# A change to a kernel

A Trainium2 kernel in raw Bass. Each change is traced through the code before it is run; then its result is given, and at the end why.

## The inputs

From the reference program:

~~~python
kernel_name = 'mk_perceiver_d2_seqx_r8_3d9806'
~~~

The reference program's inputs, by name, type and shape:

~~~text
x: float32 [32, 32, 128]
ctx_1024: float32 [32, 257, 128]
L0_attn_Wk: float32 [128, 128]
L0_attn_Wv: float32 [128, 128]
L0_attn_Wr: float32 [128, 128]
L0_attn_Wo: float32 [128, 128]
L0_attn_time_decay: float32 [128]
L0_attn_time_first: float32 [128]
L0_attn_time_mix_key: float32 [128]
L0_attn_time_mix_value: float32 [128]
L0_attn_time_mix_receptance: float32 [128]
L0_ffn_shared_up: float32 [512, 128]
L0_ffn_shared_gate: float32 [512, 128]
L0_ffn_shared_down: float32 [128, 512]
L0_ffn_routed_up: float32 [7, 512, 128]
L0_ffn_routed_gate: float32 [7, 512, 128]
L0_ffn_routed_down: float32 [7, 128, 512]
L0_ffn_router_w: float32 [7, 128]
L1_xattn_w1: float32 [128, 512]
L1_xattn_b1: float32 [512]
L1_xattn_w2: float32 [512, 128]
L1_xattn_b2: float32 [128]
L1_xattn_g1: float32 [128]
L1_xattn_beta1: float32 [128]
L1_xattn_g2: float32 [128]
L1_xattn_beta2: float32 [128]
L1_xattn_g3: float32 [128]
L1_xattn_beta3: float32 [128]
L1_attn_Wq: float32 [128, 128]
L1_attn_bq: float32 [128]
L1_attn_Wk: float32 [128, 128]
L1_attn_bk: float32 [128]
L1_attn_Wv: float32 [128, 128]
L1_attn_bv: float32 [128]
L1_attn_Wo: float32 [128, 128]
L1_attn_bo: float32 [128]
L1_attn_Whel: float32 [16, 64, 8]
L1_attn_bhel: float32 [16, 64]
L1_ffn_gate: float32 [128, 16]
L1_ffn_W1: float32 [16, 128, 256]
L1_ffn_b1: float32 [16, 256]
L1_ffn_W2: float32 [16, 256, 128]
L1_ffn_b2: float32 [16, 128]
~~~

## The kernel

This version passes the check below. Parts that the changes do not touch are left out, as marked.

~~~python
import math
from contextlib import ExitStack
import concourse.bass as bass
from concourse import mybir
F32 = mybir.dt.float32
F32R = mybir.dt.float32r
BF16 = mybir.dt.bfloat16
I32 = mybir.dt.int32
ALU = mybir.AluOpType
ACT = mybir.ActivationFunctionType
AX = mybir.AxisListType
P = 128
NSEQ, T, D = 32, 32, 128
NT = NSEQ * T // P
HT = NT // 2
HN = HT * P
# ... lines 17 to 20 left out
NE0, FF0, TOP0 = 8, 512, 2
NE1, FF1, TOP1 = 16, 256, 3
FFD = 512
NH, HD, HP = 16, 8, 32
# ... lines 25 to 28 left out
VECS = [("tmk", 1), ("tmv", 1), ("tmr", 1), ("td", 1), ("tf", 1), ("db1", FFD // P), ("bqE", 2), ("bkE", 2), ("bqD", 4), ("bkD", 4),
        ("b1m", NE1 * FF1 // P)]
MATS = [("Wk", D), ("Wv", D), ("Wr", D), ("Wo", D), ("router", NE0 - 1), ("dw1", FFD), ("dw2", FFD),
# ... lines 32 to 36 left out
def offsets(table):
    at, out = 0, {}
# ... lines 39 to 42 left out
VEC_AT, VEC_W = offsets(VECS)
MAT_AT, MAT_W = offsets(MATS)
ROW_AT, ROW_W = offsets(ROWS)
CON_AT, CON_W = offsets(CONSTS)
def build(nc, d):
    with ExitStack() as ctx:
        def sb(name, shape, dt=F32):
            return ctx.enter_context(nc.sbuf_tensor(name, shape, dt))
        def sem(name):
            return ctx.enter_context(nc.semaphore(name))
        turn = [ctx.enter_context(nc.psum_tensor(f"turn{k}", [P, 512], F32)) for k in range(2)]
        pair = [ctx.enter_context(nc.psum_tensor(f"pair{k}", [P, 2, 512], F32)) for k in range(3)]
        bank = [turn[k][:, :] for k in range(2)] + [pair[k][:, j, :] for k in range(3) for j in range(2)]
        vec = sb("vec", [P, VEC_W])
        mat = sb("mat", [P, MAT_W])
        row = sb("row", [P, ROW_W])
# ... lines 59 to 65 left out
        Y = sb("Y", [P, NT, D])
        Y2b = sb("Y2b", [P, NT * D + 8])
        Y2 = Y2b[:, 0:NT * D].rearrange("p (t h) -> p t h", t=NT)
        YT = sb("YT", [P, NT * P])
        st = sb("st", [P, NT, 6])
        mv = sb("mv", [P, NT, 2])
        ve, ry, rt = sb("ve", [P, NT]), sb("ry", [P, NT]), sb("rt", [P, NT])
# ... lines 73 to 78 stand in the diff
        arena_r = sb("arena_r", [P, NSEQ * (S + 2 * D)], F32R)
        zT = arena[:, 0:NSEQ * S].rearrange("p (b s) -> p b s", s=S)
        z = arena[:, NSEQ * S:NSEQ * (S + 2 * D)].rearrange("p (b c h) -> p b c h", c=2, h=D)
        zkey = sb("zkey", [P, NT, D])
        pkey = sb("pkey", [P, NT])
        work = sb("work", [P, 18 * HN + 8])
        W0C, W1C = 3 * FF0, 2 * 2 * FF1
# ... lines 86 to 90 left out
        wraw = sb("wraw", [P, W0C])
        wh = [sb(f"wh{k}", [P, W0C], F32R) for k in range(2)]
        wl = [sb(f"wl{k}", [P, W0C], F32R) for k in range(2)]
        xch = [sb(f"xch{k}", [P, HN], F32R) for k in range(2)]
        xcl = [sb(f"xcl{k}", [P, HN], F32R) for k in range(2)]
        ph = [sb(f"ph{k}", [P, HN], F32R) for k in range(2)]
        pl = [sb(f"pl{k}", [P, HN], F32R) for k in range(2)]
        def slot(k, n=1):
            return work[:, k * HN:(k + n) * HN]
        def vcol(name, k=0, n=1):
            return vec[:, VEC_AT[name][0] + k:VEC_AT[name][0] + k + n]
        def mcol(name, k=0, n=None):
            a, w = MAT_AT[name]
            return mat[:, a + k:a + k + (w if n is None else n)]
        def rcol(name):
            return row[:, ROW_AT[name][0]:ROW_AT[name][0] + D]
        def ccol(name):
            return con[:, CON_AT[name][0]:CON_AT[name][0] + CON_AT[name][1]]
        def half(buf, h):
            return buf[:, h * HT:(h + 1) * HT, :].rearrange("p t h -> p (t h)")
        def yt(h):
            return YT[:, h * HN:(h + 1) * HN]
        def blk(ap, i):
            return ap[:, i * P:(i + 1) * P]
        ident = ccol("ident")
# ... lines 116 to 125 left out
        mix_w = lambda s, g: work[:, 13 * HN + (3 * s + g) * D:13 * HN + (3 * s + g + 1) * D]
        act_out = [slot(1), slot(2)]
        moe_copy = lambda h: slot(5 + h)
        g3f = work[0:3 * NE1, 7 * HN:9 * HN]
        sprob, spT, smask = (lambda h: slot(11 + h)), (lambda h: slot(13 + h)), (lambda h: slot(15 + h))
        hid = lambda h: slot(4 * h, 4)
# ... lines 132 to 140 stand in the diff
        oT = lambda h: slot(16)
        hsum, hm = (lambda u: hstat[:, 16 * (u % 2):16 * (u % 2) + 16]), hstat[:, 32:48]
# ... lines 143 to 160 stand in the diff
        zT_loaded, z_loaded = ([sem(f"{n}_loaded{t}") for t in range(NT)] for n in ("zT", "z"))
        rw_loaded = sem("rw_loaded")
        dve_step, act_step, pool_step = sem("dve_step"), sem("act_step"), sem("pool_step")
        const_ready = sem("const_ready")
        eps_ready, n_var, n_inv = sem("eps_ready"), sem("n_var"), sem("n_inv")
        tok_ready = sem("tok_ready")
        tr_done = sem("tr_done")
        feat_ready = sem("feat_ready")
        y_hi, y_lo, y_lo2 = sem("y_hi"), sem("y_lo"), sem("y_lo2")
        c_scores, c_max, c_probs, c_key, c_ptr, c_pT, c_out, c_x = (
            sem("c_" + n) for n in ("scores", "max", "probs", "key", "ptr", "pT", "out", "x"))
        k_turned, k_seq, k_spread, k_key = (sem("k_" + n) for n in ("turned", "seq", "spread", "key"))
        r_decay = sem("r_decay")
        r_omt, r_w, r_kvr, r_er, r_arg, r_relu, r_exp, r_rw, r_out = (
            sem("r_" + n) for n in ("omt", "w", "kvr", "er", "arg", "relu", "exp", "rw", "out"))
        m_logits, m_shift, m_exp, m_parts, m_gT, m_g3, m_gf = (
            sem("m_" + n) for n in ("logits", "shift", "exp", "parts", "gT", "g3", "gf"))
        LOGITS, MIXED_OUT = [bank[0], bank[6]], [bank[2], bank[6]]
# ... lines 179 to 187 stand in the diff
            "wload", "whi", "wsplit", "gbc", "xcm", "xch", "xcp", "gate", "mm", "act", "mul", "hi", "prod", "down",
            "copied", "back", "x")} for k in range(2)]
        stored = sem("stored")
# ... lines 191 to 201 left out
        WC = FF0
        WCH0, WCH1 = W0C // WC, W1C // WC
# ... lines 204 to 215 left out
        def _(sp):
            xv = d["x"].rearrange("(t p) h -> p t h", p=P)
            sp.dma_start(X[:, :, :], xv).then_inc(x_loaded, 16)
            sp.dma_start(con[:, :], d["con"]).then_inc(con_loaded, 16)
            sp.dma_start(zlast[:, :], d["zlast"].rearrange("s t h -> s (t h)")).then_inc(zl_loaded, 16)
            for t in range(NT):
                sp.dma_start(zT[:, SPT * t:SPT * t + SPT, :], d["zT"][t]).then_inc(zT_loaded[t], 16)
                sp.dma_start(z[:, SPT * t:SPT * t + SPT, :, :], d["z"][t]).then_inc(z_loaded[t], 16)
            sp.dma_start(vec[:, :], d["vec"]).then_inc(rw_loaded, 16)
# ... lines 225 to 238 stand in the diff
                with sp.Fori(1, n) as e:
                    sp.wait_ge(m["wsplit"], (WCH0, WCH1)[k] * e)
                    sp.dma_start(wraw[:, 0:cols], w[bass.ds(e, 1), :, :].rearrange("e p n -> p (e n)"))\
                        .then_inc(m["wload"], 16)
            ov = d["out"].rearrange("(t p) h -> p t h", p=P)
            for h in range(2):
                sp.wait_ge(moe[1]["x"], h + 1)
                sp.dma_start(ov[:, h * HT:(h + 1) * HT, :], X[:, h * HT:(h + 1) * HT, :]).then_inc(stored, 16)
            sp.wait_ge(stored, 32)
        @block.tensor
        def _(pe):
            turns = [0]
            def turn4(src):
                n = turns[0]
                turns[0] += 1
                pe.wait_ge(tok_ready, n + 1)
                if n >= 2:
                    pe.wait_ge(feat_ready, n - 1)
                for i in range(HT):
                    last = pe.transpose(blk(bank[n % 2], i), src(i), ident)
                last.then_inc(tr_done, 1)
                return n + 1
            def mm3(out, ah, al, bh, bl, start, stop):
                pe.matmul(out, ah, bh, start=start, stop=False)
                pe.matmul(out, ah, bl, start=False, stop=False)
                return pe.matmul(out, al, bh, start=False, stop=stop)
# ... lines 265 to 324 left out
            def moe0():
# ... lines 326 to 333 left out
                def gate(i, q):
                    k, h, f = STEPS0[q % len(STEPS0)]
                    pe.wait_ge(m["act"], len(STEPS0) * i + q + FREE0["act"])
                    a, cols = slice(f * P, (f + 1) * P), slice(h * HN, (h + 1) * HN)
# ... lines 338 to 343 left out
                def shared_value(q):
                    cols = slice(STEPS0[q][1] * HN, (STEPS0[q][1] + 1) * HN)
# ... lines 346 to 395 left out
            def moe1():
# ... lines 397 to 405 left out
                def up(i, q):
                    k, h, f = STEPS1[q % len(STEPS1)]
                    base = len(STEPS1) * i
                    cols = slice(h * HN, (h + 1) * HN)
# ... lines 410 to 515 left out
            for h in range(2):
# ... lines 517 to 519 left out
                for f in range(FFD // P):
# ... lines 521 to 525 left out
                    pe.matmul(bank[2 + u % 2], blk(mcol("dw1"), f), yt(h), start=True, stop=True).then_inc(f_h, 1)
                pe.wait_ge(f_relu, (h + 1) * (FFD // P))
                pe.wait_ge(c_pT, 2 * NT)
                for i in range(HT):
                    for f in range(FFD // P):
# ... lines 531 to 577 stand in the diff
                    pe.wait_ge(h_norm, 4 * u + 4)
                    pe.wait_ge(h_dq, u + 1)
                    pe.wait_ge(h_dk, u + 1)
                if 2 * u + p == 0:
                    pe.wait_ge(h_vb, HT)
                if 2 * u + p >= 1:
                    pe.wait_ge(h_sxa, 2 * u + p)
                    pe.wait_ge(h_sxd, 2 * u + p)
# ... lines 586 to 600 stand in the diff
                    pe.wait_ge(feat_ready, 17)
                for i in range(HT):
                    last = pe.transpose(blk(bank[0], i), blk(ex(u), i), ident)
                last.then_inc(h_et, 1)
            def weigh_values(u):
# ... lines 606 to 616 stand in the diff
                    last = pe.matmul(blk(bank[1], i), blk(ets(u), i), blk(vb(h * HT + i), g), start=True, stop=True)
                last.then_inc(h_pv, 1)
            def values(t, b):
                by_slot = mcol("WvT").rearrange("p (g s x) -> p s g x", g=4, s=4)
                for s in range(4):
                    for j in range(SPT):
                        c = (t * SPT + j) * T
                        last = pe.matmul(b[32 * s:32 * s + 32, 32 * j:32 * j + 32], YT[:, c:c + T], by_slot[:, s],
                                         start=True, stop=True)
                last.then_inc(h_v, 1)
            def turn_results(h):
                if h == 0:
                    pe.wait_ge(h_ets, 5)
                turn4(lambda i: Y[:, h * HT + i, :])
            def project_out(h):
                if h == 0:
                    pe.wait_ge(h_o, 5)
                pe.wait_ge(feat_ready, 17 + h)
                for i in range(HT):
# ... lines 636 to 687 stand in the diff
                if h == 1:
                    pe.wait_ge(h_x, 2)
                n = turn4(lambda i: Y[:, h * HT + i, :])
                pe.wait_ge(feat_ready, n)
# ... lines 692 to 694 left out
        def _(act):
            count = {"turn": 0, "step": 0, "norm": 0}
            def step(ins):
                count["step"] += 1
                ins.then_inc(act_step, 1)
                act.wait_ge(act_step, count["step"])
            def copy_turned(dst):
                n = count["turn"]
                count["turn"] += 1
                act.wait_ge(tr_done, n + 1)
                act.activation(dst, bank[n % 2], ACT.Copy).then_inc(feat_ready, 1)
# ... lines 706 to 715 left out
            def weights_hi(m, load, k, c, free):
# ... lines 717 to 719 left out
                cols = slice(c * WC, (c + 1) * WC)
                act.activation(wh[k][:, cols], wraw[:, cols], ACT.Copy).then_inc(m["whi"], 1)
            scale = float(D) ** -0.5
# ... lines 723 to 810 left out
            for h in range(2):
                act.wait_ge(a_masked, h + 1)
                for i in range(HT):
                    t = h * HT + i
                    last = act.activation(blk(sprob(h), i), blk(smask(h), i), ACT.Exp, bias=nmx[:, t:t + 1],
                                          scale=scale, accum_out=ssum[:, t:t + 1])
# ... lines 817 to 830 left out
            for h in range(2):
                copy_turned(yt(h))
                act.wait_ge(c_key, 2 * NT)
                for f in range(FFD // P):
                    u = h * (FFD // P) + f
                    act.wait_ge(f_h, u + 1)
                    act.activation(hid(h)[:, f * HN:(f + 1) * HN], bank[2 + u % 2], ACT.Relu,
                                   bias=vcol("db1", f)).then_inc(f_relu, 1)
                    if f == 0:
                        inverse_std(1 - h)
            def squares(m):
                if m >= 2:
                    act.wait_ge(h_n2, m - 1)
                for j in range(2):
                    n = 2 * m + j
                    act.wait_ge(h_hel, n + 1)
                    act.activation(sq(m)[:, j * HN:(j + 1) * HN], bank[2 + n % 4], ACT.Square).then_inc(h_sq, 1)
            def inverse(m):
                act.wait_ge(h_n2, m + 1)
                step(act.activation(n2(m), n2(m), ACT.Ln, scale=float(2 ** 20), bias=lntiny[:, :]))
                act.activation(n2(m), n2(m), ACT.Exp, scale=-0.5, bias=(cq, ck)[m % 2][:, :]).then_inc(h_inv, 1)
            def extract(u, p):
                act.wait_ge(h_s, 2 * u + p + 1)
                if u >= 2:
                    act.wait_ge(h_exp, u - 1)
                for j in (2, 3):
# ... lines 857 to 894 stand in the diff
                        act.wait_ge(h_pv, u - 3)
                    act.activation(ets(u - 2), bank[0], ACT.Copy).then_inc(h_ets, 1)
                if u < len(HEL):
# ... lines 898 to 913 stand in the diff
            round_turned(0)
            m = moe[1]
            act.sem_inc(m["act"], FREE1["act"])
            inverse_std(1)
            copy_turned(yt(1))
# ... lines 919 to 921 left out
            def relu(i, q):
# ... lines 923 to 928 left out
                at = 4 * NF1 * i + (VEC_AT["b1m"][0] + q // (2 * NF1) * NF1 + f)
# ... lines 930 to 949 left out
        def _(pool):
            pool.memset(zerob[:, :], 0.0)
            pool.memset(cq[:, :], LN2 * 10 + math.log(QF))
# ... lines 953 to 958 stand in the diff
            pool.tensor_copy(selb[:, :], con[:, CON_AT["sel0"][0]:CON_AT["sel1"][0] + CON_AT["sel1"][1]])\
                .then_inc(pool_step, 1)
            pool.wait_ge(pool_step, 1)
            pool.memset(omt[:, :], 1.0).then_inc(r_omt, 1)
# ... lines 963 to 969 stand in the diff
                c = slice(h * HN, (h + 1) * HN)
                pool.tensor_tensor(yTl[:, c], YT[:, c], yTh[:, c].bitcast(F32), ALU.subtract).then_inc(y_lo, 1)
            def weights_lo(m, nch, load, k):
                for c in range(nch):
                    cols = slice(c * WC, (c + 1) * WC)
                    pool.wait_ge(m["whi"], nch * load + c + 1)
                    pool.tensor_tensor(wl[k][:, cols], wraw[:, cols], wh[k][:, cols].bitcast(F32), ALU.subtract)\
                        .then_inc(m["wsplit"], 1)
            def pool_body0(i, last):
                weights_lo(moe[0], WCH0, 2 * i + 1, 1)
                if not last:
                    weights_lo(moe[0], WCH0, 2 * i + 2, 0)
            weights_lo(moe[0], WCH0, 0, 0)
            y_rest(0, 1)
# ... lines 984 to 1005 stand in the diff
                    pool.wait_ge(h_norm, 2 * m - 2)
                s4 = sq(m).rearrange("p (j c m) -> p j c m", j=2, c=2)
                pool.tensor_tensor(n2(m).rearrange("p (j m) -> p j m", j=2), s4[:, :, 0], s4[:, :, 1], ALU.add)\
                    .then_inc(h_n2, 1)
            def pair_hi(src, k, c):
                cols = slice(c * WC, (c + 1) * WC)
                own_wait(pool)
                pool.tensor_copy(wh[1 - k][:, cols], src[:, cols]).then_inc(moe[1]["whi"], 1)
            def pair_lo(src, load, k, c):
                cols = slice(c * WC, (c + 1) * WC)
                pool.wait_ge(moe[1]["whi"], WCH1 * load + c + 1)
# ... lines 1017 to 1025 stand in the diff
                    pair_hi(first_pair, 0, m - 7)
                if m in (9, 10):
                    pair_lo(first_pair, 0, 0, m - 9)
            def split_pair(load, k, free):
                pool.wait_ge(moe[1]["wload"], 16 * load + 16)
                pool.wait_ge(moe[1]["down"], free)
# ... lines 1032 to 1043 left out
        def _(dve):
            count = {"step": 0, "norm": 0}
            def step(ins):
                count["step"] += 1
                ins.then_inc(dve_step, 1)
                dve.wait_ge(dve_step, count["step"])
# ... lines 1050 to 1152 left out
            def routing_parts(w, call, meanwhile=None):
# ... lines 1154 to 1162 left out
                for h in range(2):
                    dve.wait_ge(m_gT, 2 * call + h + 1)
                    src = GATES_T[call][h][0:3 * w, 0:HN]
                    c = slice(h * HN, (h + 1) * HN)
                    dve.tensor_copy(g3b[0:3 * w, c], src).then_inc(m_g3, 1)
            def add_experts(m, h):
                dve.wait_ge(m["back"], h + 1)
# ... lines 1170 to 1175 stand in the diff
                if t == 5:
                    dve.wait_ge(c_x, HT)
                    var[0] = statistics((0,), X)
                if t == NT:
                    normal((0,), X, Y, var[0])
# ... lines 1181 to 1306 left out
            def other_norms(t):
                if t == 0:
                    norm1(1, var[1])
                if t == 6:
                    dve.wait_ge(c_x, NT + HT)
# ... lines 1312 to 1333 stand in the diff
                return statistics((h,), Y2)
            def decoder_end(h, n):
# ... lines 1336 to 1360 stand in the diff
                    dve.wait_ge(h_exp, u - 1)
                for j in (0, 1):
                    rows = slice(T * j, T * j + T)
                    last = dve.tensor_copy(own_scores(u, p, rows), own_banks(rows))
                last.then_inc(h_sxd, 1)
            def normalise(m):
                dve.wait_ge(h_inv, m + 1)
                if m >= 4:
                    dve.wait_ge(h_s, 2 * (m // 2) - 2)
                for j in range(2):
                    n = 2 * m + j
                    inv = n2(m)[:, j * 256:(j + 1) * 256].rearrange("p (b s) -> p b s", s=T // 2)
# ... lines 1373 to 1377 left out
            def value_blocks(t, b):
                dve.wait_ge(h_v, HT if t < HT else t // 2 * 2 + 2)
                keep = ccol("slot4").rearrange("p (a s x) -> p a s x", a=1, s=4).to_broadcast([P, 4, 4, HD])
                for j in range(SPT):
                    v = b[:, 32 * j:32 * j + 32].rearrange("p (g a x) -> p g a x", g=4, a=1).to_broadcast([P, 4, 4, HD])
                    last = dve.tensor_tensor(vb(t).rearrange("p (g b s x) -> p b g s x", g=4, b=4, s=4)[:, j], v, keep,
                                             ALU.mult)
                last.then_inc(h_vb, 1)
            def softmax_shift(u):
                dve.wait_ge(h_sxd, 2 * u + 2)
                dve.wait_ge(h_sxa, 2 * u + 2)
                s3 = sx(u).rearrange("p (g t) -> p g t", t=T)
                step(dve.tensor_reduce(hm, s3, AX.X, ALU.max))
                top = hm.rearrange("p (g a) -> p g a", a=1).to_broadcast([P, NH, T])
                dve.tensor_tensor(s3, s3, top, ALU.subtract).then_inc(h_sub, 1)
# ... lines 1393 to 1397 left out
            def result(u):
# ... lines 1399 to 1401 left out
                for j in range(SPT):
                    rows = slice(T * j, T * j + T)
                    inv = hsum(u)[rows, :].rearrange("p (i s a) -> p i s a", i=4, a=1).to_broadcast([T, HT, 4, HD])
# ... lines 1405 to 1407 left out
                last.then_inc(h_o, 1)
                if g == 3:
                    dve.wait_ge(h_o, u + 1)
                    v = Y[:, h * HT:(h + 1) * HT, :]
                    dve.tensor_tensor(v, v, along("bv"), ALU.add).then_inc(tok_ready, 1)
                    xv = X[:, h * HT:(h + 1) * HT, :]
                    step(dve.tensor_tensor(xv, xv, along("bo"), ALU.add))
# ... lines 1415 to 1457 stand in the diff
            dve.sem_inc(m["mul"], FREE1["mul"])
            dve.sem_inc(m["prod"], FREE1["prod"])
            dve.wait_ge(h_x, 2)
            layernorm((1,), X, Y)
# ... lines 1462 to 1486 left out
def kernel(**inputs):
# ... lines 1488 to 1499 left out
    def strips(m):
# ... lines 1501 to 1506 left out
    whel = np.zeros((2, 8, HD, NH // 2, 2, 2, 2, HP), f32)
    bhel = np.zeros((2, 2, HP, NH // 2, 2), f32)
    for u in range(NH // 2):
        for j in range(2):
            hd = 2 * u + j
# ... lines 1512 to 1515 left out
    whel = whel.reshape(P, -1)
    bhel = bhel.reshape(P, -1)
    hbias = np.zeros((34, 3 * FF0), f32)
# ... lines 1519 to 1526 left out
            "bqD": strips(a["L1_attn_bq"][:, None]).reshape(4, P).T, "bkD": strips(a["L1_attn_bk"][:, None]).reshape(4, P).T,
# ... lines 1528 to 1532 left out
            "WkD": strips(a["L1_attn_Wk"]), "gate": a["L1_ffn_gate"]}
    rows = {"g1": a["L1_xattn_g1"], "be1": a["L1_xattn_beta1"], "g2": a["L1_xattn_g2"], "be2": a["L1_xattn_beta2"],
# ... lines 1535 to 1537 left out
    same = tok[:, None] // T == tok[None, :] // T
# ... lines 1539 to 1580 left out
~~~

## The check

Each version is built for the chip and then run in the instruction-level simulator with its race detector on. The run must end, and the outputs must be finite and agree with the reference within bounds. A version can fail by a data race, a semaphore race, a deadlock, NaN or inf, wrong values, a read of memory that it has not written, or a refusal by the build. The simulator fills memory that was never written with NaN and refuses most reads of bytes that still belong to an earlier tile.

## Change 1, to the kernel above

~~~diff
--- before.py
+++ after.py
@@ -73,6 +73,7 @@
         nmx, ssum = sb("nmx", [P, NT]), sb("ssum", [P, NT])
         omt, tdn, step_bias = sb("omt", [P, 3]), sb("tdn", [P, 1]), sb("step_bias", [P, 2])
         hstat, lntiny = sb("hstat", [P, 48]), sb("lntiny", [P, 1])
+        hc = sb("hc", [P, 24])
         eps = sb("eps", [P, 1])
         with nc.sbuf_tensor("arena", [P, NSEQ * (S + 2 * D)], F32) as arena:
             pass
@@ -132,9 +133,14 @@
         HEL = [(u // 4, u % 4) for u in range(8)]
         aslot = lambda k: arena[:, k * HN:(k + 1) * HN]
         rot = lambda n: aslot(n % 8)
-        dot_q, dot_k = (lambda u: aslot(8 + u % 2)), (lambda u, k: aslot(10 + 2 * k + u % 2))
+        dot_q, dot_k = (lambda u: aslot(8 + u % 3)), (lambda u: aslot(11 + u % 3))
         rslot = lambda k: arena_r[:, k * HN:(k + 1) * HN]
-        qe_h, qe_l = (lambda h, w: rslot(22 + 4 * h + 2 * w)), (lambda h, w: rslot(23 + 4 * h + 2 * w))
+        stack = lambda u, w: rslot(22 + 2 * w + u % 2)
+        by_parity = lambda v: v.rearrange("p (m c) -> p c m", c=2)
+        two_rows = lambda v: v.rearrange("p (c m) -> p c m", c=2)
+        q_bias, k_bias = (lambda g: hc[:, g:g + 1]), (lambda g: hc[:, 4 + g:5 + g])
+        q_bias_lo, k_bias_lo = (lambda g: hc[:, 8 + g:9 + g]), (lambda g: hc[:, 12 + g:13 + g])
+        m_first, m_second, m_third, m_bias = (hc[:, 16 + i:17 + i] for i in range(4))
         sq = lambda m: slot(4 + 2 * (m % 2), 2)
         n2 = lambda m: slot(8 + m % 2)
         sx, ex, ets = (lambda u: slot(10 + u % 2)), (lambda u: slot(12 + u % 2)), (lambda u: slot(14 + u % 2))
@@ -143,18 +149,16 @@
         vb_at = [Y2b[:, 0:HN], wraw[:, 0:HN], arena[:, 30 * HN:31 * HN], arena[:, 31 * HN:32 * HN],
                  Y2b[:, HN:2 * HN], wraw[:, HN:2 * HN], wraw[:, 2 * HN:3 * HN], slot(17)]
         vb = lambda t: vb_at[t]
-        bias_at, ones = [ph[0], ph[1], pl[0]], pl[1]
-        def hel_bias(k):
-            r, c = (0, k) if k < 12 else (32, k - 12)
-            return blk(bias_at[c // 4], c % 4), ones[:, 8 * r:8 * r + 256]
         def own_banks(rows):
             return pair[2][rows, :, :].rearrange("p j (i k t) -> p j i k t", i=2, k=2)[:, :, :, :, rows]
         def own_scores(u, p, rows):
             return sx(u)[rows, :].rearrange("p (i j k t) -> p j i k t", i=4, j=2, k=2)[:, :, 2 * p:2 * p + 2]
-        def whel(parts, k):
-            c = k * P if k < 12 else W1C + (k - 12) * P
-            return parts[k // 12][:, c:c + P]
-        first_pair = arena[:, 14 * HN:16 * HN]
+        HEL_HI = 11
+        def whel(b, par):
+            buf, b = (wh[0], b) if b < HEL_HI else (wl[0], b - HEL_HI)
+            at = b * P + T * (1 - par)
+            return buf[:, at:at + P]
+        first_pair = arena[:, 26 * HN:28 * HN]
         def parts_of(w):
             return gpart[:, 0:NT * 3 * w].rearrange("p (t n) -> p t n", t=NT)
         x_loaded, con_loaded, par_loaded, zl_loaded = sem("x_loaded"), sem("con_loaded"), sem("par_loaded"), sem("zl_loaded")
@@ -179,9 +183,9 @@
         GATES_T = [[b.bitcast(BF16) for b in two] for two in (bank[6:8], bank[0:2])]
         a_scores, a_masked, a_out, a_y2 = (sem("a_" + n) for n in ("scores", "masked", "out", "y2"))
         f_h, f_relu, f_out, f_sum = (sem("f_" + n) for n in ("h", "relu", "out", "sum"))
-        h_w, bias_loaded, h_bias, bias_zero = sem("h_w"), sem("bias_loaded"), sem("h_bias"), sem("bias_zero")
-        h_e, h_eh, h_ec, h_hel, h_sq, h_n2, h_inv, h_norm, h_d, h_dq, h_dk, h_v, h_vb = (
-            sem("h_" + n) for n in ("e", "eh", "ec", "hel", "sq", "n2", "inv", "norm", "d", "dq", "dk", "v", "vb"))
+        h_w, h_zero, h_mask, strips_loaded, qk_loaded = (sem(n) for n in ("h_w", "h_zero", "h_mask", "strips_loaded", "qk_loaded"))
+        h_hel, h_sq, h_n2, h_inv, h_norm, h_d, h_dq, h_hk, h_qs, h_dk, h_v, h_vb = (
+            sem("h_" + n) for n in ("hel", "sq", "n2", "inv", "norm", "d", "dq", "hk", "qs", "dk", "v", "vb"))
         h_s, h_sxa, h_sxd, h_sub, h_exp, h_sum, h_et, h_ets, h_pv, h_o, h_out, h_x = (
             sem("h_" + n) for n in ("s", "sxa", "sxd", "sub", "exp", "sum", "et", "ets", "pv", "o", "out", "x"))
         moe = [{n: sem(f"moe{k}_{n}") for n in (
@@ -225,14 +229,36 @@
             n = MAT_AT["dw1"][0]
             sp.dma_start(mat[:, 0:n], d["mat"][:, 0:n]).then_inc(rw_loaded, 16)
             sp.dma_start(wraw[:, :], d["w0"][0]).then_inc(moe[0]["wload"], 16)
-            sp.dma_start(mat[:, n:MAT_W], d["mat"][:, n:MAT_W]).then_inc(par_loaded, 16)
+            a, w = MAT_AT["Whel"]
+            sp.dma_start(mat[:, n:a], d["mat"][:, n:a]).then_inc(par_loaded, 16)
+            sp.dma_start(mat[:, a + w:MAT_W], d["mat"][:, a + w:MAT_W]).then_inc(par_loaded, 16)
             sp.dma_start(row[:, :], d["row"].to_broadcast([P, ROW_W])).then_inc(par_loaded, 16)
             sp.dma_start(mb2[:, :], d["mb2"]).then_inc(par_loaded, 16)
+            sp.wait_ge(h_zero, 1)
+            blocks = lambda v: v.rearrange("p (b x) -> p b x", x=P)
+            raw, bias = blocks(d["mat"][:, a:a + w]), blocks(d["hbias"])
+            for s in range(4):
+                for rep in range(3):
+                    r = T * s + HD * rep
+                    sp.dma_start(hc[r:r + HD, 0:8], d["vec"][T * s:T * s + HD, VEC_AT["bqD"][0]:VEC_AT["bqD"][0] + 8])\
+                        .then_inc(qk_loaded, 16)
+            for s in range(4):
+                j, k = s // 2, s % 2
+                for g in range(4):
+                    pr = 2 * g + k
+                    hd = 2 * pr + j
+                    to = slice(64 * j + T, 64 * j + 2 * T)
+                    for rep in range(3):
+                        r = T * s + HD * rep
+                        sp.dma_start(blocks(mat[r:r + HD, a:a + w])[:, 2 * pr:2 * pr + 2, to],
+                                     raw[hd % 8 * HD:hd % 8 * HD + HD, 2 * pr:2 * pr + 2, 64 * j:64 * j + T])\
+                            .then_inc(strips_loaded, 16)
+                    r, b = (0, 2 * pr) if pr < 6 else (32, 2 * pr - 12)
+                    sp.dma_start(blocks(mat[T * s + 24:T * s + 26, a:a + w])[:, 2 * pr:2 * pr + 2, to],
+                                 bias[r:r + 2, b:b + 2, 64 * j:64 * j + T]).then_inc(strips_loaded, 16)
             for k, (w, cols, n) in enumerate(((d["w0"], W0C, NE0), (d["w1"], W1C, NE1 // 2))):
                 m = moe[k]
                 if k == 1:
-                    sp.wait_ge(moe[0]["wsplit"], NE0 * WCH0)
-                    sp.dma_start(wraw[0:34, :], d["hbias"]).then_inc(bias_loaded, 16)
                     sp.wait_ge(c_x, 2 * NT)
                     sp.dma_start(first_pair, w[0]).then_inc(m["wload"], 16)
                     sp.wait_ge(h_pv, len(HEL))
@@ -531,47 +557,38 @@
                         last = pe.matmul(blk(bank[4 + h], i), blk(hid(h), f * HT + i), blk(mcol("dw2"), f),
                                          start=f == 0, stop=f == FFD // P - 1)
                 last.then_inc(f_out, 1)
-            def project(h, w, b):
-                parity = yt(h).rearrange("p (m c) -> p c m", c=2)
-                for g in range(2):
-                    for c in range(2):
-                        last = pe.matmul(b[64 * c:64 * c + 64, g * 256:(g + 1) * 256],
-                                         mcol(("WqE", "WkE")[w], g * 64, 64), parity[:, c, :], start=True, stop=True)
-                last.then_inc(h_e, 1)
             def dots(u, w):
                 h, g = HEL[u]
                 cols = slice(h * HN, (h + 1) * HN)
-                if u >= 1:
-                    pe.wait_ge((h_dq, h_dk)[w], u)
+                if g == 0 and w == 0:
+                    pe.wait_ge(y_lo, 2 + h)
                 if w == 0:
-                    if u >= 3:
-                        pe.wait_ge(h_ets, u - 2)
-                    if u in (3, 4):
-                        pe.wait_ge(h_ec, u)
-                    if u >= 5:
-                        pe.wait_ge(h_vb, min(HT + 2 * (u - 4), NT))
-                    if u == 7:
-                        pe.wait_ge(feat_ready, 17)
+                    if u >= 1:
+                        pe.wait_ge(h_dq, u)
+                    if u >= 4:
+                        pe.wait_ge(h_ets, u - 3)
+                    if u >= 6:
+                        pe.wait_ge(h_vb, HT + 2 * (u - 5))
                 else:
-                    if u >= 3:
-                        pe.wait_ge(h_o, u - 2)
-                    if u == 7:
-                        pe.wait_ge(h_x, 1)
+                    if u >= 1:
+                        pe.wait_ge(h_dk, u)
+                    if u == 3:
+                        pe.wait_ge(feat_ready, 16)
+                    if u >= 4:
+                        pe.wait_ge(h_o, u - 3)
                 mm3(bank[w], blk(xch[w], g), blk(xcl[w], g), yTh[:, cols], yTl[:, cols], True, True).then_inc(h_d, 1)
             def rotate(u, w, j):
-                h, g = HEL[u]
-                n, pr = 4 * u + 2 * w + j, 2 * g + j
+                n = 4 * u + 2 * w + j
+                if j == 0:
+                    pe.wait_ge((h_qs, h_dk)[w], u + 1)
                 if n == 3:
                     pe.wait_ge(f_sum, 2)
                 if n >= 4:
                     pe.wait_ge(h_norm, n - 3)
-                cols = slice((pr // 4) * 256, (pr // 4 + 1) * 256)
                 for c in range(2):
-                    bias, one = hel_bias(2 * pr + c)
-                    o = bank[2 + n % 4][:, c * 256:(c + 1) * 256]
-                    pe.matmul(o, bias, one, start=True, stop=False)
-                    last = mm3(o, whel(wh, 2 * pr + c), whel(wl, 2 * pr + c), qe_h(h, w)[:, cols], qe_l(h, w)[:, cols],
-                               False, True)
+                    for par in range(2):
+                        last = pe.matmul(bank[2 + n % 4][:, c * 256:(c + 1) * 256], whel(4 * (u % 4) + 2 * j + c, par),
+                                         stack(u, w)[:, par * 256:(par + 1) * 256], start=par == 0, stop=par == 1)
                 last.then_inc(h_hel, 1)
             def score(u, p):
                 if p == 0:
@@ -586,15 +603,20 @@
                 for i in range(2):
                     cols = slice((2 * p + i) * P, (2 * p + i + 1) * P)
                     for k in range(2):
-                        for n, (a, b) in enumerate(((rot(4 * u + k), rot(4 * u + 2 + k)), (dot_q(u), dot_k(u, k)))):
-                            for j in range(2):
-                                rows = slice(64 * j, 64 * j + 64)
-                                last = pe.matmul(pair[2][:, j, (2 * i + k) * P:(2 * i + k + 1) * P], a[rows, cols],
-                                                 b[rows, cols], start=n == 0, stop=n == 1, skip_group_check=True)
+                        for j in range(2):
+                            o = pair[2][:, j, (2 * i + k) * P:(2 * i + k + 1) * P]
+                            rows = slice(64 * j, 64 * j + 64)
+                            pe.matmul(o, rot(4 * u + k)[rows, cols], rot(4 * u + 2 + k)[rows, cols],
+                                      start=True, stop=False, skip_group_check=True)
+                        for j in range(2):
+                            o = pair[2][:, j, (2 * i + k) * P:(2 * i + k + 1) * P]
+                            rows = slice(64 * j + T * k, 64 * j + T * k + T)
+                            last = pe.matmul(o, dot_q(u)[rows, cols], dot_k(u)[rows, cols],
+                                             start=False, stop=True, skip_group_check=True)
                 last.then_inc(h_s, 1)
             def turn_weights(u):
                 pe.wait_ge(h_exp, u + 1)
-                pe.wait_ge(h_dq, min(u + 3, 8))
+                pe.wait_ge(h_dq, min(u + 4, 8))
                 if u >= 1:
                     pe.wait_ge(h_ets, u)
                 if u == 5:
@@ -606,11 +628,9 @@
                 h, g = HEL[u]
                 pe.wait_ge(h_ets, u + 1)
                 pe.wait_ge(h_vb, HT * (h + 1))
-                pe.wait_ge(h_dk, min(u + 3, 8))
+                pe.wait_ge(h_dk, min(u + 4, 8))
                 if u >= 1:
                     pe.wait_ge(h_o, u)
-                if u == 0:
-                    pe.wait_ge(feat_ready, 16)
                 if u == 5:
                     pe.wait_ge(h_x, 1)
                 for i in range(HT):
@@ -636,52 +656,40 @@
                     last = pe.matmul(blk(bank[1], i), blk(oT(h), i), mcol("WoT"), start=True, stop=True)
                 last.then_inc(h_out, 1)
             n = turn4(lambda i: Y[:, i, :])
+            pe.wait_ge(h_w, 1)
+            for w in range(2):
+                dots(0, w)
             pe.wait_ge(feat_ready, n)
-            for w in range(2):
-                project(0, w, bank[6 + w])
-            pe.wait_ge(h_w, 1)
-            pe.wait_ge(h_bias, 1)
+            for t in range(HT):
+                values(t, blk(bank[6], t))
             for u in range(len(HEL) + 2):
-                if u % 4 == 0 and u < len(HEL):
-                    pe.wait_ge(y_lo, 2 + u // 4)
-                    pe.wait_ge(h_ec, 2 + u // 2)
                 if u < len(HEL):
                     for w in range(2):
-                        dots(u, w)
-                    for w in range(2):
-                        if u == 2 and w == 1:
-                            pe.wait_ge(h_dk, 3)
-                            turn4(lambda i: Y[:, HT + i, :])
                         for j in range(2):
                             rotate(u, w, j)
-                if u == 0:
-                    for t in range(HT):
-                        values(t, blk(bank[6], t))
-                if u >= 2 and u != 8:
+                if u + 1 < len(HEL):
+                    for w in range(2):
+                        dots(u + 1, w)
+                if u == 7:
+                    project_out(0)
+                if 1 <= u <= len(HEL):
+                    score(u - 1, 0)
+                if u >= 2:
                     turn_weights(u - 2)
                 if 1 <= u <= len(HEL):
-                    score(u - 1, 0)
-                if u == 8:
-                    turn_weights(6)
-                    score(7, 1)
-                if 2 <= u <= 5:
-                    pe.wait_ge(h_dq, u + 1)
+                    score(u - 1, 1)
+                if u == 1:
+                    pe.wait_ge(h_dk, 3)
+                    turn4(lambda i: Y[:, HT + i, :])
+                if u in (4, 5):
+                    pe.wait_ge(h_dq, u + 2)
                     pe.wait_ge(h_ets, u - 1)
-                    if u == 2:
-                        pe.wait_ge(feat_ready, 16)
-                    if u <= 3:
-                        project(1, u - 2, bank[0])
-                    else:
-                        for t in (2 * (u - 4), 2 * (u - 4) + 1):
-                            values(HT + t, blk(bank[0], t))
+                    for t in (2 * (u - 4), 2 * (u - 4) + 1):
+                        values(HT + t, blk(bank[0], t))
                 if u == 6:
                     turn_results(0)
                 if u >= 2:
                     weigh_values(u - 2)
-                if 1 <= u < len(HEL):
-                    score(u - 1, 1)
-                if u == 6:
-                    project_out(0)
             turn_results(1)
             project_out(1)
             for h in range(2):
@@ -857,38 +865,39 @@
                     rows = slice(T * j, T * j + T)
                     last = act.activation(own_scores(u, p, rows), own_banks(rows), ACT.Copy)
                 last.then_inc(h_sxa, 1)
-            def project(h, w, b):
-                act.wait_ge(h_e, 2 * h + w + 1)
-                for g in range(2):
-                    c = slice(g * 256, (g + 1) * 256)
-                    last = act.activation(qe_h(h, w)[:, c], b[:, c], ACT.Identity, bias=vcol(("bqE", "bkE")[w], g))
-                last.then_inc(h_eh, 1)
+            def prep(u):
+                g = u % 4
+                act.wait_ge(h_d, 2 * u + 1)
+                if u >= 3:
+                    act.wait_ge(h_s, 2 * u - 4)
+                act.activation(dot_q(u), bank[0], ACT.Identity, bias=q_bias(g))
+                act.activation(two_rows(stack(u, 0)), by_parity(bank[0]), ACT.Identity, bias=q_bias_lo(g), scale=m_second)\
+                    .then_inc(h_dq, 1)
+                act.wait_ge(h_d, 2 * u + 2)
+                act.activation(two_rows(stack(u, 1)), by_parity(bank[1]), ACT.Identity, bias=k_bias_lo(g), scale=m_second)\
+                    .then_inc(h_hk, 1)
             inverse_std(0)
             copy_turned(yt(0))
-            for w in range(2):
-                project(0, w, bank[6 + w])
             round_turned(0)
+            act.wait_ge(h_w, 1)
+            prep(0)
             inverse_std(1)
             for u in range(len(HEL) + 2):
                 if u < len(HEL):
-                    act.wait_ge(h_d, 2 * u + 1)
-                    if u >= 2:
-                        act.wait_ge(h_s, 2 * u - 2)
-                    act.activation(dot_q(u), bank[0], ACT.Identity, bias=vcol("bqD", u % 4)).then_inc(h_dq, 1)
+                    squares(2 * u)
+                    squares(2 * u + 1)
                 if u >= 2:
                     act.wait_ge(h_sub, u - 1)
                     if u >= 4:
                         act.wait_ge(h_et, u - 3)
                         act.wait_ge(h_sum, u - 3)
                     act.activation(ex(u - 2), sx(u - 2), ACT.Exp, scale=0.5 * float(HD) ** -0.5).then_inc(h_exp, 1)
+                if u + 1 < len(HEL):
+                    prep(u + 1)
                 if u < len(HEL):
-                    squares(2 * u)
-                    if u == 2:
-                        copy_turned(yt(1))
-                    squares(2 * u + 1)
                     inverse(2 * u)
-                if u == 8:
-                    extract(7, 0)
+                if 1 <= u <= len(HEL):
+                    extract(u - 1, 0)
                 if u >= 2:
                     act.wait_ge(h_et, u - 1)
                     if u >= 4:
@@ -898,16 +907,13 @@
                     inverse(2 * u + 1)
                 if u == 0:
                     inverse_std(1)
-                if u == 2:
+                if 1 <= u <= len(HEL):
+                    extract(u - 1, 1)
+                if u == 1:
+                    copy_turned(yt(1))
                     round_turned(1)
-                if 1 <= u < len(HEL):
-                    extract(u - 1, 0)
-                if u in (2, 3):
-                    project(1, u - 2, bank[0])
                 if u == 6:
                     copy_turned(oT(0))
-                if 1 <= u <= len(HEL):
-                    extract(u - 1, 1)
             inverse_std(0)
             copy_turned(oT(1))
             copy_turned(yt(0))
@@ -953,6 +959,8 @@
             pool.memset(lntiny[:, :], 1e-26)
             pool.memset(eps[:, :], EPS).then_inc(eps_ready, 1)
             pool.memset(ck[:, :], LN2 * 10)
+            pool.memset(hc[:, :], 0.0)
+            pool.memset(mcol("Whel"), 0.0).then_inc(h_zero, 1)
             pool.wait_ge(con_loaded, 16)
             pool.tensor_copy(identb[:, :], ident)
             pool.memset(g3b[:, :], 0.0)
@@ -963,7 +971,7 @@
             pool.wait_ge(rw_loaded, 32)
             pool.wait_ge(r_omt, 1)
             pool.tensor_tensor(omt[:, :], omt[:, :], vcol("tmk", 0, 3), ALU.subtract).then_inc(r_omt, 1)
-            pool.wait_ge(par_loaded, 3 * 16)
+            pool.wait_ge(par_loaded, 4 * 16)
             pool.sem_inc(const_ready, 1)
             def y_rest(h, n):
                 pool.wait_ge(y_hi, n)
@@ -984,22 +992,34 @@
             bodies(pool, NE0 // 2, pool_body0)
             pool.wait_ge(moe[0]["down"], SUMMED[0][1])
             pool.wait_ge(tok_ready, 8)
-            for b in bias_at:
-                pool.memset(b[:, :].bitcast(F32), 0.0)
-            pool.memset(ones[:, :].bitcast(F32), 0.0).then_inc(pool_step, 1)
-            pool.wait_ge(pool_step, 2)
-            for r in (0, 32):
-                pool.memset(ones[r:r + 2, 8 * r:8 * r + 256].bitcast(F32), 1.0).then_inc(bias_zero, 1)
-            pool.wait_ge(bias_zero, 2)
-            parts = [(wh[0][:, :], wl[0][:, :], mcol("Whel", 0, W0C)),
-                     (wh[1][:, W1C:W1C + HN], wl[1][:, W1C:W1C + HN], mcol("Whel", W0C, HN)),
-                     (xch[0][:, :], xcl[0][:, :], mcol("WqD")), (xch[1][:, :], xcl[1][:, :], mcol("WkD"))]
-            for hi, lo, w in parts:
+            pool.memset(wl[0][:, 5 * P:5 * P + T].bitcast(F32), 0.0)
+            a = MAT_AT["WqD"][0]
+            qk = mat[:, a:a + 8 * P].rearrange("p (s x) -> p s x", x=T)
+            for rep in (1, 2):
+                pool.tensor_copy(qk[:, :, HD * rep:HD * rep + HD], qk[:, :, 0:HD]).then_inc(pool_step, 1)
+            pool.wait_ge(qk_loaded, 12 * 16)
+            pool.wait_ge(h_mask, 4)
+            pool.tensor_scalar(hc[:, 0:8], hc[:, 0:8], m_bias, None, ALU.add).then_inc(pool_step, 1)
+            pool.wait_ge(strips_loaded, 64 * 16)
+            whole = HEL_HI * P + T
+            parts = [(wh[0][:, 0:whole], mcol("Whel", 0, whole)), (wl[0][:, 0:5 * P], mcol("Whel", HEL_HI * P, 5 * P))]
+            for w, raw in parts:
+                pool.tensor_scalar(w, raw, m_third, None, ALU.mult).then_inc(pool_step, 1)
+            pool.wait_ge(pool_step, 4)
+            pool.tensor_scalar(hc[:, 8:16], hc[:, 0:8], m_second, None, ALU.mult)
+            strips = [(xch[0][:, :], xcl[0][:, :], mcol("WqD")), (xch[1][:, :], xcl[1][:, :], mcol("WkD"))]
+            for hi, lo, w in strips:
                 pool.tensor_copy(hi, w).then_inc(pool_step, 1)
-            pool.wait_ge(pool_step, 6)
-            for hi, lo, w in parts:
+            pool.wait_ge(pool_step, 8)
+            for w, raw in parts:
+                pool.tensor_tensor(w, raw, w.bitcast(F32), ALU.subtract)
+            for hi, lo, w in strips:
                 last = pool.tensor_tensor(lo, w, hi.bitcast(F32), ALU.subtract)
             last.then_inc(h_w, 1)
+            def stack_q(u):
+                pool.wait_ge(h_dq, u + 1)
+                s = two_rows(stack(u, 0))
+                pool.tensor_tensor(s, by_parity(dot_q(u)), s.bitcast(F32), ALU.subtract).then_inc(h_qs, 1)
             def add_squares(m):
                 pool.wait_ge(h_sq, 2 * m + 2)
                 if m >= 2:
@@ -1017,9 +1037,12 @@
                 pool.tensor_tensor(wl[1 - k][:, cols], src[:, cols], wh[1 - k][:, cols].bitcast(F32), ALU.subtract)\
                     .then_inc(moe[1]["wsplit"], 1)
             y_rest(0, 3)
+            stack_q(0)
             for m in range(2 * len(HEL)):
                 add_squares(m)
-                if m == 6:
+                if m % 2 == 1 and m // 2 + 1 < len(HEL):
+                    stack_q(m // 2 + 1)
+                if m == 3:
                     y_rest(1, 4)
                 if m in (7, 8):
                     pool.wait_ge(moe[1]["wload"], 16)
@@ -1170,6 +1193,13 @@
                 dve.tensor_tensor(half(X, h), BACK[h], half(X, h), ALU.add).then_inc(m["x"], 1)
             dve.wait_ge(x_loaded, 16)
             layernorm((0, 1), X, Y)
+            in_strip = ident.rearrange("p (s x) -> p s x", x=T)
+            for m, (a, b) in zip((m_first, m_second, m_third, m_bias), ((0, 8), (8, 16), (16, 24), (24, T))):
+                dve.wait_ge(h_zero, 1)
+                step(dve.tensor_reduce(m, in_strip[:, :, a:b], AX.XY, ALU.add))
+            dve.tensor_reduce(hc[:, 20:21], in_strip[:, :, 25:26], AX.XY, ALU.add).then_inc(h_mask, 3)
+            dve.wait_ge(h_mask, 3)
+            dve.tensor_tensor(m_third, m_third, hc[:, 20:21], ALU.add).then_inc(h_mask, 1)
             dve.wait_ge(k_key, 2)
             var = [0, 0]
             def first_half(t):
@@ -1312,22 +1342,11 @@
                     norm2(0, statistics((0,), Y2))
             cross(1, other_norms)
             norm2(1, statistics((1,), Y2))
-            def stage_bias():
-                dve.wait_ge(bias_loaded, 16)
-                dve.wait_ge(bias_zero, 2)
-                for c, b in enumerate(bias_at):
-                    raw = wraw[0:34, c * HN:(c + 1) * HN]
-                    step(dve.tensor_copy(b[0:34, :], raw))
-                    last = dve.scalar_tensor_tensor(b[0:34, :], b[0:34, :].bitcast(F32), ccol("biaslo")[0:34, :], raw,
-                                                    ALU.mult, ALU.add)
-                last.then_inc(h_bias, 1)
             def decoder_sum(h):
                 dve.wait_ge(tok_ready, 13 + h)
                 dve.wait_ge(tr_done, 13 + h)
                 v = Y2[:, h * HT:(h + 1) * HT, :]
                 step(dve.tensor_tensor(v, v, along("b2"), ALU.add))
-                if h == 0:
-                    stage_bias()
                 dve.wait_ge(f_out, h + 1)
                 dve.tensor_tensor(half(Y2, h), bank[4 + h], half(Y2, h), ALU.add).then_inc(f_sum, 1)
                 dve.wait_ge(f_sum, h + 1)
@@ -1336,25 +1355,17 @@
                 normal((h,), Y2, Y2, n, lambda h: step(affine(h, Y2, "g3", "be3")))
                 step(dve.tensor_tensor(half(X, h), half(Y2, h), half(X, h), ALU.add))
                 return statistics((h,), X)
-            def split_qk(h, w, b):
-                dve.wait_ge(h_eh, 2 * h + w + 1)
-                for g in range(2):
-                    c = slice(g * 256, (g + 1) * 256)
-                    last = dve.scalar_tensor_tensor(qe_l(h, w)[:, c], b[:, c], vcol(("bqE", "bkE")[w], g),
-                                                    qe_h(h, w)[:, c].bitcast(F32), ALU.add, ALU.subtract)
-                last.then_inc(h_ec, 1)
             normal((0,), X, Y, decoder_end(0, decoder_sum(0)))
             var[1] = decoder_sum(1)
-            for w in range(2):
-                split_qk(0, w, bank[6 + w])
             var[1] = decoder_end(1, var[1])
-            def mask_dot(u):
-                dve.wait_ge(h_d, 2 * u + 2)
-                if u >= 2:
-                    dve.wait_ge(h_s, 2 * u - 2)
-                bias = vcol("bkD", u % 4)
-                dve.tensor_scalar(dot_k(u, 0), bank[1], bias, ccol("maskA"), ALU.add, ALU.mult)
-                dve.tensor_scalar(dot_k(u, 1), bank[1], bias, ccol("maskB"), ALU.add, ALU.mult).then_inc(h_dk, 1)
+            def keys(u):
+                dve.wait_ge(h_hk, u + 1)
+                if u >= 3:
+                    dve.wait_ge(h_s, 2 * u - 4)
+                dve.tensor_scalar(dot_k(u), bank[1], k_bias(u % 4), m_first, ALU.add, ALU.mult)
+                s = two_rows(stack(u, 1))
+                dve.scalar_tensor_tensor(s, by_parity(bank[1]), k_bias(u % 4), s.bitcast(F32), ALU.add, ALU.subtract)\
+                    .then_inc(h_dk, 1)
             def extract(u, p):
                 dve.wait_ge(h_s, 2 * u + p + 1)
                 if u >= 2:
@@ -1415,43 +1426,36 @@
             def add_out(h):
                 dve.wait_ge(h_out, h + 1)
                 dve.tensor_tensor(half(X, h), bank[1], half(X, h), ALU.add).then_inc(h_x, 1)
-            dve.wait_ge(h_bias, 1)
+            dve.wait_ge(h_w, 1)
+            keys(0)
+            for t in range(HT):
+                value_blocks(t, blk(bank[6], t))
             for u in range(len(HEL) + 2):
-                if u < len(HEL):
-                    mask_dot(u)
                 if u == 8:
                     extract(7, 0)
                 if u >= 2:
                     softmax_sum(u - 2)
+                if 1 <= u < len(HEL):
+                    extract(u - 1, 0)
+                if u == 7:
+                    add_out(0)
+                if u + 1 < len(HEL):
+                    keys(u + 1)
                 if u == 9:
                     var[0] = statistics((0,), X)
                 if u < len(HEL):
                     normalise(2 * u)
-                if 1 <= u < len(HEL):
-                    extract(u - 1, 0)
-                if u < len(HEL):
                     normalise(2 * u + 1)
                 if u == 0:
-                    for t in range(HT):
-                        value_blocks(t, blk(bank[6], t))
-                if u == 1:
                     normal((1,), X, Y, var[1])
-                if u in (2, 3):
-                    split_qk(1, u - 2, bank[0])
                 if u in (4, 5):
                     for t in (2 * (u - 4), 2 * (u - 4) + 1):
                         value_blocks(HT + t, blk(bank[0], t))
-                if u == 8:
-                    extract(7, 1)
-                    softmax_shift(7)
+                if 1 <= u <= len(HEL):
+                    extract(u - 1, 1)
+                    softmax_shift(u - 1)
                 if u >= 2:
                     result(u - 2)
-                if 1 <= u < len(HEL):
-                    extract(u - 1, 1)
-                if u == 6:
-                    add_out(0)
-                if 1 <= u < len(HEL):
-                    softmax_shift(u - 1)
             normal((0,), X, Y, var[0])
             add_out(1)
             m = moe[1]
~~~

### Trace

1. Hunks in order.
- Tiles: adds `hc` [P,24]. `dot_q`/`dot_k` become three-deep in arena slots 8-13. `stack` takes `rslot` 22-25, and `hc` gets bias and mask columns.
- Bias and weights: the `ones` and bias blocks go. `whel` becomes a sliding window over `wh[0]`/`wl[0]`, and `first_pair` moves to slots 26-27.
- Semaphores: six removed, six added (`h_zero`, `h_mask`, `strips_loaded`, `qk_loaded`, `h_hk`, `h_qs`).
- SP: Whel is cut out of the bulk `mat` load. 12 small DMAs go into `hc` and 64 into Whel; the `wraw` bias load goes.
- PE: `project` goes; `dots`, `rotate`, `score` and the loop order change on banks 0, 1, 2-5, 6-7.
- ACT: `prep` replaces `project` and the loop is reordered.
- Pool: two memsets, new weight preparation, `stack_q`.
- DVE: masks from `ident` after the first layernorm; `keys` replaces `mask_dot`; loop reordered.

2. Setup counts. Whel DMAs: 4 strips * 4 groups * (3+1) = 64, and `pool.wait_ge(strips_loaded, 64 * 16)` agrees. `hc`: 4*3 = 12, agreeing with `12 * 16`. `par_loaded` now has two `mat` pieces, `row` and `mb2`, so `4 * 16` agrees. SP waits `h_zero`, posted by the Whel memset, which follows the `hc` memset on Pool. Each Pool core handles its share in order and completion needs all eight, so both memsets have landed before the DMAs.

3. Pool step counts. `selb` gives 1, two `qk` copies 3, the `m_bias` add 4, two masked weights 6, two strip copies 8. `wait_ge(pool_step, 4)` precedes the read of `hc[:, 0:8]` and of the copied strips; `wait_ge(pool_step, 8)` precedes the subtractions. All increments come from one engine, so the values have one meaning.

4. Does the window leave written data? `wh[0]` gets 11*128+32 = 1440 of 1536 columns; block 10 with `par` 0 reads 1312..1440. `wl[0]` gets 640 columns plus the memset 640..672; block 15 with `par` 0 reads 544..672. Data sits at columns 64j+32..64j+64 of a block, so the 32 columns borrowed from the next block are zero. Closed.

5. Arithmetic. The weight is first `raw*m_third`, then `raw` minus that: high parts in rows 0-15 and 24, low parts in rows 16-23 and 25. `stack` is `m_second*q`, then `q` minus that: high in rows 0-7 and 16-23, low in 8-15, and 1 in the bias rows. The sum is hi*hi + lo*hi + hi*lo + bias. The dot uses `dot_k` masked by `m_first`, so the replicas add nothing.

6. Buffers. `stack(u)` shares with u-2; `prep(u)` runs after `squares(2*(u-1)+1)`, which has waited for all rotations of u-1. `dot_q(u)` shares with u-3, closed by `wait_ge(h_s, 2*u-4)`, which ends score u-3. Arena and `arena_r` appear to alias, but slots 0-7, 8-13, 22-25, 26-27 and 30-31 are disjoint. The `wraw` users `value_blocks` come after `h_w`, which Pool posts after its last `weights_lo`.

7. Bank 0. `dots(0,0)` waits `y_lo` 2, after ACT has copied the turn. At trip 2, `dots(3,0)` waits `h_dq` 3, then `turn_weights(0)` waits `h_dq` 4. At trip 5, `dots(6,0)` waits `h_vb` 6, covering values 4 and 5; values 6 and 7 wait `h_dq` 7 and `h_ets` 4. At trip 6, `dots(7,0)` waits `h_vb` 8. Every reader is covered.

8. Bank 1. The trip 1 turn waits `h_dk` 3; `dots(3,1)` waits `feat_ready` 16; `weigh_values(0)` waits `h_dk` 4; `dots(4,1)` waits `h_o` 1. At trip 7 `project_out(0)` waits `h_o` 5 and `feat_ready` 17, after `weigh_values(4)` waited `h_dk` 8; `weigh_values(5)` waits `h_x` 1. ACT reads bank 1 before posting `h_hk`, on which `keys` waits, so the two readers never meet.

9. Is there a cycle? At trip u, `rotate(u)` needs `h_qs` and `h_dk` u+1, made in the engines' trip u-1. `dots(u+1)` needs `h_ets` u-2 and `h_o` u-2, also from u-1. ACT `prep(u+1)` needs those dots; `keys(u+1)` follows. DVE's `extract(u-1,0)` precedes `keys`, so `score(u-1,1)` gets `h_sxd` 2u-1. At trip 8, `extract(7,0)`, `softmax_sum(6)`, `extract(7,1)` meet PE's scores in order. No cycle appears.

10. Score row tiles. The 64-row product into bank 6 is followed by the 32-row product, whose rows lie within the same 64. The next 64-row product overlaps those again, and the other j uses bank 7. The TensorE page of the Trainium skill allows row starts 0/32/64/96, so row 96 is legal. `start=False` adds onto bits that the first product set.

11. The mask block on DVE: `step(dve.tensor_reduce(m, in_strip[:, :, a:b], AX.XY, ALU.add))`, where `in_strip` views `ident`, part of `con`. Who orders the DMA `sp.dma_start(con[:, :], d["con"]).then_inc(con_loaded, 16)` before this read? The printed waits before it are `x_loaded` 16 and `h_zero` 1. Pool posts `h_zero` just before its own `pool.wait_ge(con_loaded, 16)`, so `h_zero` says nothing of `con`. `x_loaded` belongs to the previous DMA; the DMA page of the Trainium skill says that DMAs on one queue are not ordered, and here the awaited one is the earlier anyway.

12. Could `layernorm((0, 1), X, Y)` order it? It works on X and Y with the inverse deviation from ACT; `eps_ready` is posted before Pool's `con_loaded` wait too. PE needs `ident` for its turns, but no printed line before the masks makes DVE wait for PE; `dve.wait_ge(k_key, 2)` stands only after the new block. The bodies of `layernorm` and the opening helpers are left out, so a wait hidden there could close this.

13. The remaining mask steps close: `h_mask` goes 3, then 4. `m_third` was stepped before its in-place add, and the sum column is waited for. Pool uses the masks after `h_mask` 4.

14. Weighing: buffers, banks and loop counts close. What stays open is the DVE read of `ident` against the `con` DMA, which no printed wait orders. The forecast is a data race there, with moderate confidence because part of DVE's opening is left out.

Verdict before the run: it fails with a data race (chance of passing: 44 in 100).

### Result

The version failed with a data race.

~~~text
PsumBankConflict: PSUM bank conflict (core 0): PE WRITE(pair2) and the earlier PE WRITE(pair2) both use PSUM bank 6, partitions 0-31, and nothing orders them: the earlier instruction is PE instruction #1094 and engine PE is only synchronized with PE instructions through #1069. PSUM collision: two Tensor Engine matmuls from different row tiles (stationary operands at SBUF partitions 0 and 32, tiling mode 32x128) write the same PSUM bank quadrant (partitions 0-127 and 0-127) without ordering. The PE array runs different row tiles of one tiling mode concurrently; on trn2 this is NRT error 1004 (PSUM_COLLISION) at 4 or more fp32 columns per matmul and silently wrong sums at 1-2 columns.
Prior Instruction I-1540 :  PE Matmult out=[dt.float32@pair2_set:[[1024, 128], [1, 128]]] in=[dt.float32@arena_set+5632:[[16416, 32], [1, 128]], dt.float32@arena_set+4096:[[16416, 32], [1, 128]]] start_tensor_calc=False stop_tensor_calc=True tile_size=(32, 128) tile_position=(0, 0) 
Current Instruction I-1544 :  PE Matmult out=[dt.float32@pair2_set+128:[[1024, 128], [1, 128]]] in=[dt.float32@arena_set+530944:[[16416, 32], [1, 128]], dt.float32@arena_set+529408:[[16416, 32], [1, 128]]] start_tensor_calc=False stop_tensor_calc=True tile_size=(32, 128) tile_position=(32, 0) 
~~~

## Trying a fix

Bank 6 is `pair[2][:, 0, :]`. In `score(0, 0)` at i = 0, I-1540 is the 32-row product for k = 0, j = 0 at partition 0. I-1544 is its twin for k = 1: 530944 = 32 * 16416 + 5632, so partition 32, written at column 128. The change's line `rows = slice(64 * j + T * k, 64 * j + T * k + T)` moves the row tile with k while the bank follows j alone, so two 32x128 row tiles share a bank under queue order only. Bank 7 has the same slip with rows 64 and 96. A repair must let the k = 0 products complete before those of k = 1. With k outermost, one completion wait per call suffices; the next call waits `h_sxa` and `h_sxd`.

~~~diff
--- before.py
+++ after.py
@@ -185,4 +185,5 @@
         f_h, f_relu, f_out, f_sum = (sem("f_" + n) for n in ("h", "relu", "out", "sum"))
         h_w, h_zero, h_mask, strips_loaded, qk_loaded = (sem(n) for n in ("h_w", "h_zero", "h_mask", "strips_loaded", "qk_loaded"))
+        h_rowtile = sem("h_rowtile")
         h_hel, h_sq, h_n2, h_inv, h_norm, h_d, h_dq, h_hk, h_qs, h_dk, h_v, h_vb = (
             sem("h_" + n) for n in ("hel", "sq", "n2", "inv", "norm", "d", "dq", "hk", "qs", "dk", "v", "vb"))
@@ -601,7 +602,10 @@
                     pe.wait_ge(h_sxa, 2 * u + p)
                     pe.wait_ge(h_sxd, 2 * u + p)
-                for i in range(2):
-                    cols = slice((2 * p + i) * P, (2 * p + i + 1) * P)
-                    for k in range(2):
+                for k in range(2):
+                    if k == 1:
+                        last.then_inc(h_rowtile, 1)
+                        pe.wait_ge(h_rowtile, 2 * u + p + 1)
+                    for i in range(2):
+                        cols = slice((2 * p + i) * P, (2 * p + i + 1) * P)
                         for j in range(2):
                             o = pair[2][:, j, (2 * i + k) * P:(2 * i + k + 1) * P]
~~~

The wait counts the last k = 0 product, so both earlier row tiles have finished before rows 32 and 96 write. Calls come in the order 2u+p, so the count is exact and cannot deadlock. Each `start=True` still follows the finished sums of its bank. One semaphore is added. Risks are a later fault in the reordered loop, or a check between the 64-row and 32-row tiles; the message names only tiles of one mode. Passing is likelier than not. Chance of passing: 72 in 100.

The patched version passed the check.

The run confirms that the message is gone and the rest of the reordered loop passes; the patched version was not run on a chip. The patch cures the fault and keeps the 32-row products and the single `dot_k`. It adds one wait per call between the k = 0 and the k = 1 products. The try's "A repair must" was too strict: with one row tile per bank, as before change 1, this wait is not needed. The wait also holds the k = 1 64-row products, which the message's rule did not require. Bank 7 is mended by the same wait.

## Why change 1 failed

The deciding rule is that of the PSUM page of the Trainium skill: two TensorE writes from different row tiles of one tiling mode into one bank × quadrant need ordering, and disjoint columns do not help. The 64-row products issued between them do not count as ordering in the checker.

Before change 1 both products used `rows = slice(64 * j, 64 * j + 64)`, with two masked key copies, so in `score` each bank saw one row tile.

A chip may be harmed too: for two such writes running at once the page gives error 1004 at 4 or more columns, and here there are 128. Whether the 64-row products between these two would keep them apart is not settled here. This kernel was not run on a chip.

The trace in hindsight. The forecast of a data race was right, but by a wrong cause: steps 11, 12 and 14 blamed the `ident` read against the `con` DMA. The patched version still reads `in_strip` after only the printed `x_loaded` and `h_zero` waits, and the check accepts it. Steps 11 and 12 read the printed lines rightly, but their doubt rested on left-out lines, the bodies of `layernorm` and of the opening helpers.

Step 10 held the right lines but compared each 32-row product only with the 64-row ones ("overlaps those again"), omitting k = 0 against k = 1.

Step 14's "buffers, banks and loop counts close" is false of the banks: 6 and 7 were both open. The counts in steps 2 and 3 recompute.

To carry over. When a change narrows or moves a matmul's contraction rows, list for each PSUM bank × quadrant the row tiles of every matmul of the same tiling mode that writes it, across loop trips. Two different ones need ordering, even on disjoint columns, or outputs in separate banks or quadrants.
